# A change to a kernel

A Trainium2 kernel in raw Bass. Each change is traced through the code before it is run; then its result is given, and at the end why.

## The inputs

From the reference program:

~~~python
kernel_name = 'mk_decoder_postln_d1_seqx_r4_bf3e67'
~~~

The reference program's inputs, by name, type and shape:

~~~text
x: float32 [32, 256, 256]
fside_BxSxS_0: float32 [32, 256, 256]
ctx_1024: float32 [32, 77, 256]
mask_Bx16xSxS_bk1: bool [32, 16, 256, 256]
L0_attn_Wqkv: float32 [768, 256]
L0_attn_Wproj: float32 [256, 256]
L0_attn_bproj: float32 [256]
L0_xattn_Wq: float32 [1024, 256]
L0_xattn_bq: float32 [1024]
L0_xattn_Wk: float32 [1024, 256]
L0_xattn_bk: float32 [1024]
L0_xattn_Wgk: float32 [1024, 256]
L0_xattn_bgk: float32 [1024]
L0_xattn_Wv: float32 [1024, 256]
L0_xattn_bv: float32 [1024]
L0_xattn_Wgv: float32 [1024, 256]
L0_xattn_bgv: float32 [1024]
L0_xattn_Wo: float32 [256, 1024]
L0_xattn_bo: float32 [256]
L0_ffn_gate_weight: float32 [8, 256]
L0_ffn_ln_gamma: float32 [256]
L0_ffn_ln_beta: float32 [256]
L0_ffn_wi: float32 [8, 256, 1024]
L0_ffn_wo: float32 [8, 1024, 256]
L0_ffn_conf_w1: float32 [128, 256]
L0_ffn_conf_b1: float32 [128]
L0_ffn_conf_w2: float32 [1, 128]
L0_ffn_conf_b2: float32 [1]
L0_ffn_comp_w: float32 [1, 256]
L0_ffn_comp_b: float32 [1]
~~~

## The kernel

This version passes the check below. Parts that the changes do not touch are left out, as marked.

~~~python
from contextlib import ExitStack
from dataclasses import dataclass
import concourse.bass as bass
from concourse import mybir
ALU = mybir.AluOpType
ACT = mybir.ActivationFunctionType
AX = mybir.AxisListType
F32 = mybir.dt.float32
BF16 = mybir.dt.bfloat16
U8 = mybir.dt.uint8
F32R = mybir.dt.float32r
I32 = mybir.dt.int32
U32 = mybir.dt.uint32
P = 128
B, S, C = 32, 256, 256
TT = S // P
# ... lines 17 to 19 left out
XH, DK = 16, 64
XF = XH * DK
PAIRS = XH // 2
G = 77
NK = S + G
KT_TILES = (P, P, G)
PW = 3 * P
STEPS = XH * TT
E, I = 8, 1024
CAP = 512
ST = CAP // P
IT = I // P
TILES = B * TT
# ... lines 33 to 35 left out
SCALE = DK ** -0.5
NL = LD * HP + HP
# ... lines 38 to 40 left out
GROUPS = [(c, min(GROUP, B * G - c)) for c in range(0, B * G, GROUP)]
# ... lines 42 to 63 left out
def wait(eng, sem, value):
    if not isinstance(value, int) or value > 0:
        eng.wait_ge(sem, value)
# ... lines 67 to 76 left out
def decoder_kernel(nc, io):
    with ExitStack() as keep:
        def dram(name, shape):
            return nc.dram_tensor(name, shape, F32, kind="Internal").ap()
        x2_dram = dram("x2_dram", [B, P, TT, C])
        slots_dram = dram("slots_dram", [E * CAP, C])
        rows_dram = dram("rows_dram", [E * CAP, C])
        consts = keep.enter_context(nc.sbuf_tensor("consts", [P, 3 * P + NL + E], F32))
# ... lines 85 to 87 left out
        gk_dram = dram("gk_dram", [PAIRS, P, B * G])
        gv_dram = dram("gv_dram", [B * G, XF])
# ... lines 90 to 107 left out
def prepare(nc, io, consts, weights, gk_dram, gv_dram):
    with ExitStack() as ctx:
# ... lines 110 to 125 left out
        gk_ps = [ctx.enter_context(nc.psum_tensor(f"gk_ps{i}", [P, 512], F32)) for i in range(OUTS)]
        gv_ps = [ctx.enter_context(nc.psum_tensor(f"gv_ps{i}", [P, 512], F32)) for i in range(OUTS)]
# ... lines 128 to 145 left out
        def value_tiles():
            return [(g, t, rows, c0 + t, i) for g, (c0, size) in enumerate(GROUPS) for t, rows in token_tiles(size)
# ... lines 148 to 151 left out
        def _(sp):
            def load_piece(n):
                wait(sp, stage_split, n - STAGES + 1)
                src = stages[n][0]
                sp.dma_start(stage[:, n % STAGES, 0:src.shape[-1]], src).then_inc(staged[n % STAGES], 16)
            def load_group(g):
                c0, size = GROUPS[g]
                wait(sp, ctx_split, g - 1)
                batches = slice(c0 // G, (c0 + size) // G)
                for k in range(KC):
                    sp.dma_start(ctx_in[:, g % 2, k, 0:size].rearrange("p (b n) -> p b n", n=G),
                                 io["f_t"][batches, :, k, S:NK].rearrange("b p n -> p b n")
# ... lines 164 to 178 left out
            for n, (g, t, rows, token, i) in enumerate(value_tiles()):
# ... lines 180 to 184 left out
                sp.dma_start(gv_dram[token:token + rows, i * 512:i * 512 + 512],
                             weights.gv_out[0:rows, n % OUTS, :]).then_inc(weights.gv_stored[n % OUTS], 16)
# ... lines 187 to 190 left out
        def _(pe):
            def products(out, lhs, rhs):
                for k in range(KC):
                    for i, (x, y) in enumerate(((0, 0), (0, 1), (1, 0))):
                        mm = pe.matmul(out, lhs[x][:, k], rhs[y][:, k], start=(k == 0 and i == 0),
                                       stop=(k == KC - 1 and i == 2))
                return mm
            def part(w, cols):
                return [h[:, :, cols] for h in w]
            def keys(n, g, j):
                size = GROUPS[g][1]
                wait(pe, gk_ready, n - OUTS + 1)
                products(gk_ps[n % OUTS][:, 0:size], part(wgk, slice(j * P, j * P + P)), part(ctx_t[g % 2], slice(0, size))
                         ).then_inc(gk_full, 1)
            def values(n, g, t, rows, i):
                wait(pe, gv_ready, n - OUTS + 1)
                products(gv_ps[n % OUTS][0:rows, :], part(ctx_t[g % 2], slice(t, t + rows)),
# ... lines 208 to 210 left out
            for g in range(len(GROUPS)):
# ... lines 212 to 214 left out
                for j in range(PAIRS):
# ... lines 216 to 218 left out
                    if done < len(tiles) and tiles[done][0] == g:
                        _, t, rows, _, i = tiles[done]
                        values(done, g, t, rows, i)
# ... lines 222 to 226 left out
            for j in range(PAIRS):
                mm = pe.transpose(gk_ps[j // 4][:, j % 4 * P:j % 4 * P + P], v_bias[:, 0, j * P:j * P + P], consts[:, 0:P])
                if j % 4 == 3:
                    mm.then_inc(bv_full, 1)
            pe.wait_ge(bv_ready, 2)
            pe.wait_ge(gv_ready, n_gv)
            for j in range(PAIRS):
                for i, w in enumerate(weights.wo):
                    mm = pe.matmul(gv_ps[0][:, 0:C], bv_rows[:, j, :], w[:, j, :].bitcast(F32), start=(j == 0 and i == 0),
                                   stop=(j == PAIRS - 1 and i == 1))
            mm.then_inc(bo_full, 1)
        @block.scalar
        def _(act):
            def round_piece(n):
                act.wait_ge(staged[n % STAGES], 16 * (n // STAGES) + 16)
                src, halves = stages[n]
                act.activation(halves[0], stage[:, n % STAGES, 0:src.shape[-1]], ACT.Copy).then_inc(stage_rounded, 1)
# ... lines 244 to 252 left out
            for n in range(n_gk):
# ... lines 254 to 256 left out
                wait(act, weights.gk_stored[n % OUTS], 16 * (n // OUTS))
# ... lines 258 to 266 left out
        def _(dve):
            def split_piece(n):
                dve.wait_ge(stage_rounded, n + 1)
                src, halves = stages[n]
                dve.tensor_tensor(halves[1], stage[:, n % STAGES, 0:src.shape[-1]], halves[0].bitcast(F32),
                                  ALU.subtract).then_inc(stage_split, 1)
# ... lines 273 to 275 left out
            dve.tensor_tensor(gv_bias[:, :], v_bias[:, 1, :], v_bias[:, 0, :], ALU.subtract).then_inc(biases_ready, 1)
            dve.tensor_tensor(gk_bias[:, :], weights.col_bias[:, 2, :], weights.col_bias[:, 1, :], ALU.subtract
# ... lines 278 to 281 left out
            for n, (g, t, rows, token, i) in enumerate(value_tiles()):
                dve.wait_ge(gv_full, n + 1)
                wait(dve, weights.gv_stored[n % OUTS], 16 * (n // OUTS))
                dve.tensor_tensor(weights.gv_out[0:rows, n % OUTS, :], gv_ps[n % OUTS][0:rows, :],
                                  gv_bias[0:rows, i * 512:i * 512 + 512], ALU.add).then_inc(gv_ready, 1)
# ... lines 287 to 298 left out
        def _(pool):
            for g, (c0, size) in enumerate(GROUPS):
# ... lines 301 to 309 left out
                pool.tensor_tensor(lo, src, hi.bitcast(F32), ALU.subtract).then_inc(ctx_split, 1)
def attention_and_router(nc, io, consts, weights, weight, gather_at, half_pow, x2_dram, slots_dram, gk_dram, gv_dram):
    with ExitStack() as ctx:
# ... lines 313 to 321 left out
        before = consts[:, P:2 * P]
# ... lines 323 to 327 left out
        x_t_in = sb("x_t_in", [P, KC, S])
        x_t = split("x_t", [P, KC, S])
        x_in = sb("x_in", [P, TT, C])
        f_t_in = sb("f_t_in", [P, KC, S])
        f_t = split("f_t", [P, KC, S])
        mask_in = sb("mask_in", [P, 2, STEPS // 4, S], U8)
        mask_add = sb("mask_add", [P, 4 * RING, NK], BF16)
        e_x = sb("e_x", [P, 4, C])
        lin_q = sb("lin_q", [P, KC, S])
# ... lines 337 to 340 left out
        lin_at = sb("lin_at", [P, KC, S])
# ... lines 342 to 349 left out
        x1_t = split("x1_t", [P, KC, S])
        q_s = sb("q_s", [P, RING, S])
        k_s = sb("k_s", [P, RING, NK])
        v_s = sb("v_s", [P, 3, XF])
        masked = sb("masked", [P, 4, NK])
        low = sb("low", [P, STEPS])
        prob = sb("prob", [P, 4, PW])
        total = sb("total", [P, STEPS])
        inv_total = sb("inv_total", [P, STEPS])
        prob_t = sb("prob_t", [P, 2, 3, S])
        o_t = split("o_t", [P, S])
# ... lines 361 to 367 left out
        tok_t = sb("tok_t", [P, KC, S])
# ... lines 369 to 388 left out
        score = [bank(f"score{i}") for i in range(4)]
        prt = [bank("prt0"), bank("prt1")]
        proj = bank("proj")
# ... lines 392 to 406 left out
        x1_ready, x1_t_full, x1_rounded, x1_split = (
            sem("x1_ready"), sem("x1_t_full"), sem("x1_rounded"), sem("x1_split"))
        x1_bias_ready = sem("x1_bias_ready")
        q_full, q_ready, k_full, k_ready = sem("q_full"), sem("q_ready"), sem("k_full"), sem("k_ready")
        v_full, v_ready = sem("v_full"), sem("v_ready")
        mask_ready, score_full, masked_ready = sem("mask_ready"), sem("score_full"), sem("masked_ready")
# ... lines 413 to 415 left out
        out_full, o_rounded, o_ready = sem("out_full"), sem("o_rounded"), sem("o_ready")
# ... lines 417 to 431 left out
        def plain(t):
            return t.bitcast(F32)
        def periods(eng, period):
            period(-1)
            period(0)
            with eng.Fori(1, B - 1) as p:
                period(p)
            period(B - 1)
            period(B)
        @block.sync
        def _(sp):
            def load_x_t(b):
                wait(sp, x_split, b)
                stand(sp, sp_stood)
                sp.dma_start(x_t_in[:, :, :], batch_of(io["x_t"], b)).then_inc(x_t_loaded, 16)
            def load_x(b):
                wait(sp, z_ready, b)
                stand(sp, sp_stood)
                sp.dma_start(x_in[:, :, :], batch_of(io["x"], b)).then_inc(x_loaded, 16)
            def load_f_t(b):
                wait(sp, f_split, b)
                stand(sp, sp_stood)
                sp.dma_start(f_t_in[:, :, :], batch_of(io["f_t"], b)[:, :, 0:S]).then_inc(f_t_loaded, 16)
            def load_mask(b, u):
                wait(sp, mask_ready, PAIRS * b + 2 * u - 2)
                stand(sp, sp_stood)
                n = STEPS // 4
# ... lines 459 to 464 left out
            def load_grid_keys(b, j):
                wait(sp, score_full, STEPS * b + 4 * (j - RING) + 4)
                stand(sp, sp_stood)
                sp.dma_start(k_s[:, j % RING, S:NK], gk_dram[j][:, bass.ds(b * G, G)]).then_inc(gk_loaded[j % RING], 16)
            def load_grid_values(b, i):
                wait(sp, out_full, PAIRS * b - (0 if i else PAIRS // 2))
                stand(sp, sp_stood)
                cols = slice(i * 512, i * 512 + 512)
                sp.dma_start(v_s[0:G, 2, cols], gv_dram[bass.ds(b * G, G), cols]).then_inc(gv_loaded[i], 16)
            def period(p):
                attend, front, route = parts(p)
# ... lines 476 to 487 left out
                if route:
# ... lines 489 to 503 left out
                if route:
# ... lines 505 to 521 left out
        def _(pe):
            def multiply(out, lhs, rhs, tiles, first=True, last=True, **how):
                if isinstance(lhs, tuple):
# ... lines 525 to 528 left out
                for k in range(tiles):
                    for i, (x, y) in enumerate(terms):
                        at = k * len(terms) + i
                        mm = pe.matmul(out, x[:, k], y[:, k], start=first and at == 0, stop=last and at == n - 1, **how)
                return mm
            def part(x, *index):
                if isinstance(x, tuple):
                    return tuple(h[(slice(None), slice(None)) + index] for h in x)
                return x[(slice(None), slice(None)) + index]
            def transposed(ps, src):
                blocks = [(k, t) for k in range(KC) for t in range(TT)]
                for n, (k, t) in enumerate(blocks):
                    mm = pe.transpose(ps[:, n * P:n * P + P], src[:, t, k * P:k * P + P], ident)
                return mm
            def clear(p, j, k):
                attend, front, route = parts(p)
# ... lines 545 to 547 left out
                if front and (j, k) in ((6, 2), (7, 1)):
                    pe.wait_ge(v_ready, value_at(n, {6: 0, 7: 2}[j]))
                if front and j in (1, 2) and k < 3:
                    pe.wait_ge(feature_ready, 4 * n + 2 * (j - 1) + k)
                if front and (j, k) == (2, 3):
                    pe.wait_ge(lin_kv_ready, n + 1)
                if front and j == 3 and k < 3:
                    pe.wait_ge(lin_a_ready, TT * n + k)
                if front and (j, k) == (4, 1):
                    pe.wait_ge(lin_at_ready, n + 1)
                if front and (j, k) == (5, 1):
                    pe.wait_ge(z_ready, n + 1)
                if front and (j, k) == (6, 1):
                    pe.wait_ge(x1_split, n + 1)
                if route and (j, k) == (4, 3):
                    pe.wait_ge(tok_t_ready, p)
                if route and (j, k) == (5, 2):
                    pe.wait_ge(logit_ready, p)
                if attend and (j, k) == (7, 3):
                    pe.wait_ge(own_rank_ready, p + 1)
            def fill(p, j, k):
                attend, front, _ = parts(p)
                if attend:
                    pe.wait_ge(masked_ready, STEPS * p + 4 * j + k + 1)
                elif front:
                    for i in range(1, j):
                        clear(p, i, k)
# ... lines 575 to 581 stand in the diff
                for t in range(TT):
                    for i in range(2):
                        m = 2 * t + i
                        if m > 0:
                            if j == 0:
                                clear(p - 1, PAIRS - 1, m)
                            else:
                                clear(p, j - 1, m)
# ... lines 590 to 596 stand in the diff
                if j == 0:
                    pe.wait_ge(f_split, b + 1)
                f = slice(j * P, j * P + P)
                multiply(proj[:, 0:S], part(wk, f), f_t, KC).then_inc(k_full, 1)
            def values(b, n, ps):
                t, cols = n // 2, slice(n % 2 * 512, n % 2 * 512 + 512)
                multiply(ps[:, :], part(f_t, slice(t * P, t * P + P)), part(wv, cols), KC).then_inc(v_full, 1)
            def transposes(p, j, m):
                s = STEPS * p + 4 * j + m
                wait(pe, prob_t_ready, s - 1)
                pe.wait_ge(dve_weighted if m % 2 else pool_weighted, STEPS // 2 * p + 2 * j + m // 2 + 1)
                for k in range(3):
                    mm = pe.transpose(prt[m % 2][:, k * P:k * P + P], prob[:, m, k * P:k * P + P], ident)
                mm.then_inc(prt_full, 1)
            def weighted_values(b, j):
                if j % (PAIRS // 2) == 0:
# ... lines 613 to 623 stand in the diff
                if j == 0:
                    wait(pe, o_proj_free, b)
                pe.wait_ge(o_ready, PAIRS * b + j + 1)
                for t in range(TT):
                    mm = multiply(o_proj[:, t * C:t * C + C],
                                  tuple(o[:, t * P:t * P + P].unsqueeze(1) for o in o_t),
                                  tuple(w[:, j:j + 1, :] for w in wo), 1, first=(j == 0 and t == 0),
                                  last=(j == PAIRS - 1), skip_group_check=True)
                if j == PAIRS - 1:
                    mm.then_inc(o_proj_full, 1)
            def others(p, j):
                attend, front, route = parts(p)
                n = p + 1
                if j == 0 and attend:
                    values(p, 1, fill(p, j, 1))
                if j == 1 and front:
                    pe.wait_ge(x_split, n + 1)
                    for t in range(TT):
                        multiply(fill(p, j, 1 + t)[:, :], part(x_t, slice(t * P, t * P + P)),
                                 part(wqkv, slice(C, 3 * C)), KC).then_inc(lin_kv_full, 1)
                if j == 2 and front:
                    for k in range(KC):
                        multiply(fill(p, j, 1 + k)[:, 0:S], part(wqkv, slice(k * P, k * P + P)), x_t, KC
                                 ).then_inc(lin_q_full, 1)
                    ps = fill(p, j, 3)
                    pe.wait_ge(feature_ready, 4 * n + TT)
                    for k in range(KC):
                        for t in range(TT):
                            mm = pe.matmul(ps[:, k * NL:k * NL + NL], lin_k[:, t, k * P:k * P + P], lin_v[:, t, k, :],
                                           start=(t == 0), stop=(t == TT - 1))
                    mm.then_inc(lin_sum_full, 1)
                if j == 3:
                    if front:
                        pe.wait_ge(feature_ready, 4 * n + 4)
                        pe.wait_ge(lin_kv_ready, n + 1)
                        for t in range(TT):
                            ps = fill(p, j, 1 + t)
                            for k in range(KC):
                                mm = pe.matmul(ps[:, k * NL:k * NL + NL], lin_q[:, k, t * P:t * P + P],
                                               lin_kv[:, k, :], start=True, stop=True)
                            mm.then_inc(lin_out_full, 1)
                if j == 4:
# ... lines 666 to 671 left out
                    if route:
# ... lines 673 to 675 left out
                if j == 5:
                    if front:
                        ps = fill(p, j, 1)
                        pe.wait_ge(lin_at_ready, n + 1)
                        for t in range(TT):
                            mm = multiply(ps[:, t * C:t * C + C], lin_at[:, :, t * P:t * P + P], wproj, KC)
                        mm.then_inc(lin_proj_full, 1)
                    if route:
                        ps = fill(p, j, 2)
                        pe.wait_ge(tok_t_ready, p)
                        for t in range(TT):
                            mm = multiply(ps[:, t * E:t * E + E], tok_t[:, :, t * P:t * P + P], wgate, KC)
                        mm.then_inc(logits_full, 1)
                if j == 6 and front:
                    pe.wait_ge(f_split, n + 1)
                    values(n, 0, fill(p, j, 2))
                    ps = fill(p, j, 1)
                    pe.wait_ge(x1_ready, n + 1)
                    transposed(ps, x1).then_inc(x1_t_full, 1)
                if j == 7:
                    if route:
                        ps = fill(p, j, 3)
                        pe.wait_ge(seen_ready, p)
                        pe.matmul(ps[:, 0:TT * E], before, onehot[:, :, :], start=True, stop=False)
                        pe.matmul(ps[:, 0:TT * E], ones, seen[:, :, :], start=False, stop=True).then_inc(rank_full, 1)
                    if front:
                        values(n, 2, fill(p, j, 1))
# ... lines 703 to 708 stand in the diff
                        queries(p, j + 1)
# ... lines 710 to 723 stand in the diff
                        transposes(p, j, 1)
                    if j < PAIRS - 2 and attend:
                        keys(p, j + 2)
                    if j >= PAIRS - 2 and front:
# ... lines 728 to 739 stand in the diff
        @block.scalar
        def _(act):
            def keys(b, j):
                act.wait_ge(k_full, PAIRS * b + j + 1)
                wait(act, score_full, STEPS * b + 4 * (j - RING) + 4)
                act.activation(k_s[:, j % RING, 0:S], proj[:, 0:S], ACT.Copy).then_inc(k_ready, 1)
            def queries(b, j):
                act.wait_ge(q_full, PAIRS * b + j + 1)
                wait(act, score_full, STEPS * b + 4 * (j - RING) + 4)
                act.activation(q_s[:, j % RING, :], proj[:, 0:S], ACT.Identity,
                               bias=col_bias[:, 0, j:j + 1]).then_inc(q_ready, 1)
            def values(b, n, k):
                t, cols = n // 2, slice(n % 2 * 512, n % 2 * 512 + 512)
                act.wait_ge(v_full, value_at(b, n))
                wait(act, out_full, PAIRS * b - (0 if n % 2 else PAIRS // 2))
                act.activation(v_s[:, t, cols], score[k][:, :], ACT.Copy).then_inc(v_ready, 1)
            def exponential(p, j, m):
                s = STEPS * p + 4 * j + m
                c = column(4 * j + m)
                act.wait_ge(masked_ready, s + 1)
                wait(act, prt_full, s - 3)
                act.activation(prob[:, m, 0:NK], masked[:, m, :], ACT.Exp, bias=low[:, c:c + 1], scale=-1.0,
                               accum_out=total[:, c:c + 1]).then_inc(prob_ready, 1)
            def copy_transposed(p, j, m):
                t, i = m // 2, m % 2
                act.wait_ge(prt_full, STEPS * p + 4 * j + m + 1)
                wait(act, out_full, PAIRS * p + j)
                act.activation(prob_t[:, i, :, t * P:t * P + P],
                               prt[m % 2][:, 0:PW].rearrange("p (k q) -> p k q", k=3), ACT.Copy
# ... lines 769 to 775 stand in the diff
                if j == 0 and attend:
                    values(p, 1, 1)
                if j == 1 and front:
                    for t in range(TT):
                        act.wait_ge(lin_kv_full, TT * n + t + 1)
                        act.activation(lin_v[:, t, :, 0:P], score[1 + t][:, C:2 * C].rearrange("p (k c) -> p k c", k=KC),
                                       ACT.Copy)
                        act.activation(e_x[:, t, :], score[1 + t][:, 0:C], ACT.Exp).then_inc(exp_ready, 1)
                if j == 2 and front:
                    for k in range(KC):
                        act.wait_ge(lin_q_full, KC * n + k + 1)
                        act.activation(e_x[:, TT + k, :], score[1 + k][:, 0:S], ACT.Exp).then_inc(exp_ready, 1)
                if j == 4:
                    if attend:
                        values(p, 3, 2)
                    if front:
                        act.wait_ge(lin_t_full, n + 1)
                        act.activation(flat(lin_at), score[1][:, :], ACT.Copy).then_inc(lin_at_ready, 1)
                    if route:
                        act.wait_ge(tok_t_full, p)
                        act.activation(flat(tok_t), score[3][:, :], ACT.Copy).then_inc(tok_t_ready, 1)
                if j == 6:
                    if route:
                        act.wait_ge(rel_ready, p)
                        act.activation(e_rel[:, :, :], rel[:, :, :], ACT.Exp).then_inc(e_rel_ready, 1)
                    if front:
                        values(n, 0, 2)
                        act.wait_ge(x1_t_full, n + 1)
                        act.activation(flat(x1_t[0]), score[1][:, :], ACT.Copy).then_inc(x1_rounded, 1)
                if j == 7 and front:
                    values(n, 2, 1)
# ... lines 807 to 812 stand in the diff
                    if j < PAIRS - 1 and attend:
                        queries(p, j + 1)
                    if j == PAIRS - 1 and front:
                        queries(p + 1, 0)
# ... lines 817 to 826 stand in the diff
                        copy_transposed(p, j, 1)
                    if j < PAIRS - 2 and attend:
                        keys(p, j + 2)
                    if j >= PAIRS - 2 and front:
                        keys(p + 1, j - PAIRS + 2)
                    if attend:
                        copy_transposed(p, j, 2)
                        copy_transposed(p, j, 3)
            act.wait_ge(pool_zeros, 2)
            act.wait_ge(dve_zeros, 1)
            periods(act, period)
        @block.vector
        def _(dve):
            def moments(src, st, m, var, link, ready):
                for t in range(TT):
                    last = dve.bn_stats(st[:, t, :], src[:, t, :])
                link(last)
                stand(dve, dve_stood)
                for t in range(TT):
                    last = dve.bn_aggr(m[:, t, :], st[:, t, :])
                link(last)
                dve.tensor_scalar(var[:, :], m[:, :, 1], EPS_LN, None, ALU.add).then_inc(ready, 1)
            def normalise(dst, src, m, rs, ready):
                for t in range(TT):
                    last = dve.tensor_scalar(dst[:, t, :], src[:, t, :], m[:, t, 0:1], rs[:, t:t + 1],
                                             ALU.subtract, ALU.mult)
                last.then_inc(ready, 1)
            def mask_scores(p, j, m):
                s = STEPS * p + 4 * j + m
                c = column(4 * j + m)
                wait(dve, prob_ready, s - 3)
                if m == 0:
                    dve.wait_ge(mask_ready, PAIRS * p + j + 1)
                dve.wait_ge(score_full, s + 1)
                stand(dve, dve_stood)
                dve.tensor_tensor_reduce(masked[:, m, :], score[m][:, 0:NK], mask_add[:, c % (4 * RING), :], -SCALE,
                                         3e38, ALU.add, ALU.min, low[:, c:c + 1]).then_inc(masked_ready, 1)
            def invert(p, j, m):
                c = column(4 * j + m)
                dve.wait_ge(prob_ready, STEPS * p + 4 * j + m + 1)
                dve.reciprocal(inv_total[:, c:c + 1], total[:, c:c + 1]).then_inc(inv_ready, 1)
            def weigh(p, j, m):
                c = column(4 * j + m)
                dve.wait_ge(inv_ready, STEPS * p + 4 * j + m + 1)
                dve.tensor_scalar(prob[:, m, 0:NK], prob[:, m, 0:NK], inv_total[:, c:c + 1], None,
# ... lines 872 to 878 stand in the diff
                link(dve.tensor_scalar(e_x[:, i, :], e_x[:, i, :], 1.0, None, ALU.min))
                dve.scalar_tensor_tensor(out=dst, in0=ps[:, 0:C], scalar=0.0, in1=e_x[:, i, :],
                                         op0=ALU.max, op1=ALU.add).then_inc(feature_ready, 1)
            def key_features(n, link):
                for t in range(TT):
                    feature(n, t, score[1 + t], lin_k[:, t, :], link)
            def query_features(n, link):
                for k in range(KC):
                    feature(n, TT + k, score[1 + k], lin_q[:, k, :], link)
                dve.wait_ge(lin_sum_full, n + 1)
                for k in range(KC):
                    last = dve.tensor_tensor(lin_kv[:, k, :], score[3][:, k * NL:k * NL + NL], own_head, ALU.mult)
                last.then_inc(lin_kv_ready, 1)
            def linear_out(n, link):
                for t in range(TT):
                    ps = score[1 + t]
                    dve.wait_ge(lin_out_full, TT * n + t + 1)
                    sums = ps[:, 0:KC * NL].rearrange("p (k c) -> p k c", k=KC)
                    link(dve.tensor_scalar(lin_den[:, t, :, :], sums[:, :, P:NL], EPS_LIN, None, ALU.add))
                    link(dve.reciprocal(lin_den[:, t, :, :], lin_den[:, t, :, :]))
                    for k in range(KC):
                        last = dve.tensor_tensor(
                            lin_a[:, t, k * P:k * P + P].rearrange("p (h d) -> p h d", d=LD),
                            ps[:, k * NL:k * NL + P].rearrange("p (h d) -> p h d", d=LD),
                            lin_den[:, t, k, :].unsqueeze(2).to_broadcast([P, HP, LD]), ALU.mult)
                    last.then_inc(lin_a_ready, 1)
            def linear_residual(n, link):
                dve.wait_ge(lin_proj_full, n + 1)
                dve.wait_ge(x_bias_ready, n + 1)
                dve.tensor_tensor(z[:, :, :], score[1][:, :].rearrange("p (t c) -> p t c", t=TT), x_in[:, :, :],
# ... lines 909 to 911 left out
            def linear_norm(n):
                dve.wait_ge(l_rstd_ready, n + 1)
                wait(dve, x1_bias_ready, n)
                normalise(x1, z, l_mv, l_rstd, x1_ready)
            def x1_rest(n):
                dve.wait_ge(x1_rounded, n + 1)
                dve.tensor_tensor(flat(x1_t[1]), score[1][:, :], plain(flat(x1_t[0])), ALU.subtract
# ... lines 919 to 937 left out
            def logits(r, link):
                dve.wait_ge(logits_full, r + 1)
                dve.tensor_copy(logit[:, :, :], score[2][:, 0:TT * E].rearrange("p (t e) -> p t e", e=E)
# ... lines 941 to 946 left out
                dve.tensor_tensor(rel[:, :, :], logit[:, :, :], top[:, :, 0:1].to_broadcast([P, TT, E]),
                                  ALU.subtract).then_inc(rel_ready, 1)
# ... lines 949 to 953 left out
                link(dve.tensor_tensor(onehot[:, :, :], expert_no.unsqueeze(1).to_broadcast([P, TT, E]),
                                       top_f[:, :].unsqueeze(2).to_broadcast([P, TT, E]), ALU.is_equal))
                dve.tensor_tensor(seen[:, 1, :], seen[:, 0, :], onehot[:, 0, :], ALU.add).then_inc(seen_ready, 1)
            def top_weight(r, link):
                dve.wait_ge(e_rel_ready, r + 1)
                link(dve.tensor_reduce(e_sum[:, :], e_rel[:, :, :], AX.X, ALU.add))
                link(dve.reciprocal(p_top[:, :], e_sum[:, :]))
            def slots(r, link):
                dve.wait_ge(rank_full, r + 1)
                dve.tensor_tensor(own_rank[:, :, :], score[3][:, 0:TT * E].rearrange("p (t e) -> p t e", e=E),
                                  onehot[:, :, :], ALU.mult).then_inc(own_rank_ready, 1)
                dve.wait_ge(own_rank_ready, r + 2)
                link(dve.tensor_reduce(rank[:, :], own_rank[:, :, :], AX.X, ALU.add))
                link(dve.tensor_tensor(seen[:, 0, :], seen[:, 1, :], onehot[:, 1, :], ALU.add))
                link(dve.scalar_tensor_tensor(out=kept_rank[:, :], in0=rank[:, :], scalar=float(CAP), in1=rank[:, :],
                                              op0=ALU.is_lt, op1=ALU.mult))
                link(dve.tensor_scalar(beyond[:, :], rank[:, :], float(CAP), float(2 * E * CAP), ALU.is_ge, ALU.mult))
                link(dve.scalar_tensor_tensor(out=slot_f[:, :], in0=top_f[:, :], scalar=float(CAP), in1=kept_rank[:, :],
                                              op0=ALU.mult, op1=ALU.add))
                dve.tensor_tensor(scatter_at[:, :], slot_f[:, :], beyond[:, :], ALU.add).then_inc(scatter_ready, 1)
                link(dve.tensor_copy(gather_at[:, bass.ds(r * TT, TT)], slot_f[:, :]))
                link(dve.scalar_tensor_tensor(out=weight[:, bass.ds(r * TT, TT)], in0=rank[:, :], scalar=float(CAP),
                                              in1=p_top[:, :], op0=ALU.is_lt, op1=ALU.mult))
            def period(p):
                attend, front, route = parts(p)
                if front:
                    link, done = chain(dve, dve_chain, p + 1, CHAIN)
# ... lines 981 to 986 stand in the diff
                        mask_scores(p, j, 2)
                        invert(p, j, 0)
                        mask_scores(p, j, 3)
                    if j == 6 and front:
                        linear_norm(p + 1)
                    if attend:
                        invert(p, j, 1)
                        weigh(p, j, 1)
                        invert(p, j, 2)
                    if route:
                        if j == 1:
                            residual(p - 1, rlink)
                        if j == 2:
                            attended(p - 1, rlink)
                        if j == 3:
                            tokens(p - 1)
                        if j == 6:
                            choice(p - 1, rlink)
                        if j == 7:
                            top_weight(p - 1, rlink)
# ... lines 1007 to 1016 stand in the diff
                        if j == 2:
                            query_features(p + 1, link)
                        if j == 3:
                            linear_out(p + 1, link)
                        if j == 5:
                            linear_residual(p + 1, link)
                        if j == 6:
                            x1_rest(p + 1)
                    if j == 5 and route:
                        logits(p - 1, rlink)
                    if j == 7 and route:
                        slots(p - 1, rlink)
                    if j == 7 and attend and not route:
                        dve.sem_inc(own_rank_ready, 1)
                assert not front or done[0] == CHAIN, done
                assert not route or rdone[0] == ROUTER_CHAIN, rdone
            dve.memset(seen[:, :, :], 0.0).then_inc(dve_zeros, 1)
            dve.wait_ge(dve_zeros, 1)
            periods(dve, period)
        @block.gpsimd
        def _(pool):
            def power(dst, src, ready):
                pool.tensor_tensor(dst[:, :], src[:, :], half_pow[:, :], ALU.pow).then_inc(ready, 1)
            def mask(b, j):
                u = j // 2
                if j % 2 == 0:
                    pool.wait_ge(mask_loaded[u % 2], 16 * (2 * b + u // 2 + 1))
                wait(pool, masked_ready, STEPS * b + 4 * (j - RING) + 4)
                stand(pool, pool_stood)
                slot, half_at = j % RING * 4, j % 2 * 4
                pool.tensor_scalar(mask_add[:, slot:slot + 4, 0:S], mask_in[:, u % 2, half_at:half_at + 4, :], MASKED,
                                   1.0, ALU.mult, ALU.mult).then_inc(mask_ready, 1)
            def split_in(b, src, halves, half_done, ready):
                pool.tensor_copy(halves[0][:, :, :], src).then_inc(half_done, 1)
                pool.wait_ge(half_done, b + 1)
                pool.tensor_tensor(halves[1][:, :, :], src, halves[0][:, :, :].bitcast(F32),
                                   ALU.subtract).then_inc(ready, 1)
            def split_x(b):
                pool.wait_ge(x_t_loaded, 16 * b + 16)
                wait(pool, lin_q_full, KC * b)
                stand(pool, pool_stood)
                split_in(b, x_t_in[:, :, :], x_t, x_rounded, x_split)
            def split_f(b):
                pool.wait_ge(f_t_loaded, 16 * b + 16)
                wait(pool, k_full, PAIRS * b)
                stand(pool, pool_stood)
                split_in(b, f_t_in[:, :, :], f_t, f_rounded, f_split)
            def weigh(p, j, m):
                c = column(4 * j + m)
                pool.wait_ge(inv_ready, STEPS * p + 4 * j + m + 1)
# ... lines 1067 to 1069 left out
            def add_rows(dst, src, n, ready):
                for t in range(TT):
                    last = pool.tensor_tensor(dst[:, t, :], src[:, t, :], row_bias[:, n, :], ALU.add)
                last.then_inc(ready, 1)
            def affine(r):
                pool.wait_ge(normed_ready, r + 1)
                for n, op in ((2, ALU.mult), (3, ALU.add)):
                    for t in range(TT):
                        last = pool.tensor_tensor(tok[:, t, :], tok[:, t, :], row_bias[:, n, :], op)
# ... lines 1079 to 1091 left out
            def period(p):
                attend, front, route = parts(p)
                n = p + 1
                for j in range(PAIRS):
# ... lines 1096 to 1105 left out
                    if j == 1:
# ... lines 1107 to 1109 left out
                        if route:
                            pool.wait_ge(var_ready, p)
                            power(rstd, var_eps, rstd_ready)
                    if j == 2:
                        if attend:
                            pool.wait_ge(x1_ready, p + 1)
                            wait(pool, o_proj_free, p)
                            add_rows(x1_bias, x1, 1, x1_bias_ready)
                        if route:
                            pool.wait_ge(r_var_ready, p)
                            power(r_rstd, r_var, r_rstd_ready)
                    if j == 3 and route:
# ... lines 1122 to 1126 left out
                    if j == 7 and route:
# ... lines 1128 to 1131 left out
            pool.memset(mask_add[:, :, S:NK], 0.0)
# ... lines 1133 to 1136 left out
            pool.wait_ge(scattered, 32 * B)
def parts(p):
    if not isinstance(p, int):
        return True, True, True
    return 0 <= p < B, p + 1 < B, p >= 1
# ... lines 1142 to 1147 left out
def half(i):
    return slice(i * DK, i * DK + DK)
def is_zero(b):
    return isinstance(b, int) and b == 0
def batch_of(ap, b, rows=slice(None)):
    return ap[bass.ds(b, 1), :, rows, :].rearrange("b p r c -> p (b r) c")
def experts(nc, io, consts, slots_dram, rows_dram):
    with ExitStack() as ctx:
# ... lines 1156 to 1172 left out
        rows = sb("rows", [P, ST, C])
        ps_t = [ctx.enter_context(nc.psum_tensor(f"ps_t{i}", [P, 512], F32)) for i in range(2)]
        ps_h = [ctx.enter_context(nc.psum_tensor(f"ps_h{i}", [P, 512], F32)) for i in range(2)]
        ps_o = [ctx.enter_context(nc.psum_tensor(f"ps_o{i}", [P, 512], F32)) for i in range(2)]
# ... lines 1177 to 1183 left out
        o_full, o_ready = sem("o_full_e"), sem("o_ready_e")
# ... lines 1185 to 1205 left out
        def _(sp):
            def load(g, i):
                e = 2 * g + i
                wait(sp, t_full, KC * (e - 2) + KC)
                wait(sp, weight_split, PIECES * (e - 2) + PIECES)
# ... lines 1211 to 1214 left out
            def store(g, i):
                e = 2 * g + i
                sp.wait_ge(o_ready, 2 * e + 2)
                stand(sp, e_stood)
                sp.dma_start(batch_of(row_tiles, e), rows[:, :, :]).then_inc(rows_stored, 16)
# ... lines 1220 to 1232 left out
        def _(pe):
            def products(out, lhs, rhs, first, last):
                terms = [(lhs[0], rhs[0]), (lhs[0], rhs[1]), (lhs[1], rhs[0])]
                for n, (x, y) in enumerate(terms):
                    mm = pe.matmul(out, x, y, start=first and n == 0, stop=last and n == 2)
                return mm
            def transposes(g, i):
                pe.wait_ge(slots_loaded[i], 16 * g + 16)
                for k in range(KC):
                    for t in range(ST):
                        mm = pe.transpose(ps_t[k][:, t * P:t * P + P], slots_in[i][:, t, k * P:k * P + P], ident)
                    mm.then_inc(t_full, 1)
            def expert(g, i, last):
# ... lines 1246 to 1248 left out
                for f in range(IT):
                    wait(pe, gelu_ready, IT * e + f - 1)
                    for k in range(KC):
                        mm = products(ps_h[f % 2][:, :], [w[:, k, f * P:f * P + P] for w in wi[i]],
                                      [x[:, k, :] for x in slots_t], k == 0, k == KC - 1)
                    mm.then_inc(h_full, 1)
# ... lines 1255 to 1257 left out
                for v in range(ST // 2):
                    wait(pe, o_ready, 2 * e + v - 1)
                    for u in (2 * v, 2 * v + 1):
                        for f in range(IT):
                            if u == 0:
                                pe.wait_ge(hidden_split, IT * e + f + 1)
                            mm = products(ps_o[v][:, (u % 2) * C:(u % 2) * C + C],
                                          [h[:, f, u * P:u * P + P] for h in hidden],
                                          [w[:, f, :] for w in wo[i]], f == 0, f == IT - 1)
                    mm.then_inc(o_full, 1)
# ... lines 1268 to 1270 left out
        def _(act):
            def weight(g, i, n):
# ... lines 1273 to 1275 left out
                act.activation(hi, src, ACT.Copy).then_inc(weight_rounded, 1)
            def slots(g, i):
                for k in range(KC):
                    act.wait_ge(t_full, KC * (2 * g + i) + k + 1)
                    act.activation(slots_t[0][:, k, :], ps_t[k][:, :], ACT.Copy).then_inc(slots_rounded, 1)
            def expert(g, i, last):
                e = 2 * g + i
                for f in range(IT):
                    wait(act, hidden_split, IT * e + f - 1)
# ... lines 1285 to 1287 left out
                    act.activation(hidden[0][:, f, :], gelu[:, f % 2, :], ACT.Copy).then_inc(hidden_rounded, 1)
# ... lines 1289 to 1297 left out
        def _(dve):
            def plain(t):
                return t.bitcast(F32)
            def weight(g, i, n):
                dve.wait_ge(weight_rounded, PIECES * (2 * g + i) + n + 1)
                src, hi, lo = piece(i, n)
                dve.tensor_tensor(lo, src, plain(hi), ALU.subtract).then_inc(weight_split, 1)
            def slots(g, i):
                for k in range(KC):
                    dve.wait_ge(slots_rounded, KC * (2 * g + i) + k + 1)
                    dve.tensor_tensor(slots_t[1][:, k, :], ps_t[k][:, :], plain(slots_t[0][:, k, :]),
                                      ALU.subtract).then_inc(slots_split, 1)
            def expert(g, i, last):
                e = 2 * g + i
                for f in range(IT):
                    dve.wait_ge(hidden_rounded, IT * e + f + 1)
                    dve.tensor_tensor(hidden[1][:, f, :], gelu[:, f % 2, :], plain(hidden[0][:, f, :]),
                                      ALU.subtract).then_inc(hidden_split, 1)
# ... lines 1316 to 1319 left out
                for v in range(ST // 2):
                    dve.wait_ge(o_full, 2 * e + v + 1)
                    wait(dve, rows_stored, 16 * e)
                    dve.tensor_copy(rows[:, 2 * v:2 * v + 2, :],
                                    ps_o[v][:, :].rearrange("p (t c) -> p t c", t=2)).then_inc(o_ready, 1)
# ... lines 1325 to 1328 left out
def combine(nc, io, weight, gather_at, half_pow, x2_dram, rows_dram):
    R = 4
    with ExitStack() as ctx:
# ... lines 1332 to 1356 left out
        def rings(eng, batch):
            for i in range(R):
                batch(0, i, i)
            with eng.Fori(1, B // R) as g:
# ... lines 1361 to 1363 left out
        def _(sp):
            def load(g, i, b):
                wait(sp, y_ready, b - R + 1)
# ... lines 1367 to 1374 left out
            with sp.Fori(1, B // R) as g:
# ... lines 1376 to 1378 left out
            for i in range(R):
                store(B // R - 1, i, B - R + i)
            for i in range(R):
                sp.wait_ge(stored[i], 16 * (B // R))
        @block.gpsimd
        def _(pool):
            last_slot = pool.to_reg(E * CAP - 1)
            def gather(g, i, b):
                pool.wait_ge(at_ready, b + 1)
                wait(pool, y_ready, b - R + 1)
# ... lines 1389 to 1402 left out
            with pool.Fori(1, B // R) as g:
# ... lines 1404 to 1406 left out
            for b in (B - 2, B - 1):
                power(b % R, b)
        @block.scalar
        def _(act):
            def batch(g, i, b):
                act.wait_ge(offset_ready, b + 1)
                wait(act, stored[i], 16 * g)
# ... lines 1414 to 1419 left out
        def _(dve):
# ... lines 1421 to 1423 left out
            def front(g, i, b):
# ... lines 1425 to 1427 left out
                wait(dve, res_ready, b - R + 1)
                for t in range(TT):
                    last = dve.scalar_tensor_tensor(out=y[:, i, t, :], in0=got[:, i, t, :], scalar=w[:, i, t:t + 1],
# ... lines 1431 to 1458 left out
            with dve.Fori(1, B // R - 1) as g:
                ring(g)
            ring(B // R - 1, last=True)
            for b in (B - 2, B - 1):
                back(b % R, b)
def _layout(a):
# ... lines 1465 to 1470 left out
    def on_all_partitions(*rows):
        return np.broadcast_to(np.stack(rows)[None], (P, len(rows), rows[0].shape[0]))
# ... lines 1473 to 1479 left out
    out = {
        "consts": consts,
        "x": x.reshape(B, TT, P, C).transpose(0, 2, 1, 3),
        "x_t": batch_channels_first(x),
        "f_t": np.concatenate([batch_channels_first(f["fside_BxSxS_0"]), batch_channels_first(f["ctx_1024"])], axis=3),
        "mask": mask.reshape(B, XH, TT, P, S).transpose(0, 3, 1, 2, 4).reshape(B, P, STEPS, S),
# ... lines 1486 to 1501 left out
def kernel(**inputs):
# ... lines 1503 to 1509 left out
    io["out"] = nc.dram_tensor("out", (B, P, TT, C), F32, kind="ExternalOutput").ap()
# ... lines 1511 to 1513 left out
    return np.ascontiguousarray(out.transpose(0, 2, 1, 3)).reshape(B, S, C)
~~~

## The check

Each version is built for the chip and then run in the instruction-level simulator with its race detector on. The run must end, and the outputs must be finite and agree with the reference within bounds. A version can fail by a data race, a semaphore race, a deadlock, NaN or inf, wrong values, a read of memory that it has not written, or a refusal by the build. The simulator fills memory that was never written with NaN and refuses most reads of bytes that still belong to an earlier tile. The race detector takes semaphore waits and drains, with what follows from them, as order. Queue order serves between TensorE's matmuls and transposes, except in the row-tile case below; on another engine it does not order a compute instruction's write after an earlier compute instruction's read, whatever the distance. It also counts as data races, when nothing orders them, two engines on one PSUM bank and 32-partition quadrant, reads included; two matmuls from different row tiles of one tiling mode into one bank and quadrant; and two Pool instructions in which different Q7 cores both read or both write the same 16 partitions, the cores being counted from each operand's start partition. A wait on an engine's compute instruction covers its earlier compute instructions. Most reads of SBUF or PSUM bytes last written under another tensor's name are refused, padding included.

## Change 1, to the kernel above

~~~diff
--- before.py
+++ after.py
@@ -575,7 +575,6 @@
                 return score[k]
             def scores(p, j):
                 wait(pe, masked_ready, STEPS * p + 4 * j)
-                wait(pe, o_ready, PAIRS * p + j - 1)
                 pe.wait_ge(k_ready, PAIRS * p + j + 1)
                 pe.wait_ge(q_ready, PAIRS * p + j + 1)
                 pe.wait_ge(gk_loaded[j % RING], 16 * (PAIRS // RING * p + j // RING + 1))
@@ -590,7 +589,7 @@
                         pe.matmul(score[m][:, 0:NK], q_s[half(i), j % RING, t * P:t * P + P],
                                   k_s[half(i), j % RING, :], start=True, stop=True).then_inc(score_full, 1)
             def queries(b, j):
-                pe.wait_ge(k_ready, PAIRS * b + j + 1)
+                wait(pe, o_ready, PAIRS * b + j - 1)
                 multiply(proj[:, 0:S], part(wq, slice(j * P, j * P + P)), x1_t, KC).then_inc(q_full, 1)
             def keys(b, j):
                 wait(pe, q_ready, PAIRS * b + j)
@@ -613,11 +612,12 @@
                     pe.wait_ge(v_ready, value_at(b, 3 if j else 2))
                     pe.wait_ge(gv_loaded[1 if j else 0], 16 * b + 16)
                 pe.wait_ge(prob_t_ready, STEPS * b + 4 * j + 4)
+                pe.wait_ge(k_ready, PAIRS * b + min(j + 3, PAIRS + 2))
                 for k in range(3):
                     rows = KT_TILES[k]
                     for i in range(2):
                         h = 2 * j + i
-                        mm = pe.matmul(score[0][half(i), 0:S], v_s[0:rows, k, h * DK:h * DK + DK],
+                        mm = pe.matmul(proj[half(i), S:2 * S], v_s[0:rows, k, h * DK:h * DK + DK],
                                        prob_t[0:rows, i, k, :], start=(k == 0), stop=(k == 2))
                 mm.then_inc(out_full, 1)
             def output(b, j):
@@ -703,6 +703,10 @@
             def period(p):
                 attend, front, route = parts(p)
                 for j in range(PAIRS):
+                    if j == 0 and route:
+                        weighted_values(p - 1, PAIRS - 1)
+                    if j > 0 and attend:
+                        weighted_values(p, j - 1)
                     if attend:
                         scores(p, j)
                     if j < PAIRS - 1 and attend:
@@ -710,14 +714,6 @@
                     if j == PAIRS - 1 and front:
                         pe.wait_ge(x1_split, p + 2)
                         queries(p + 1, 0)
-                    if attend:
-                        pe.wait_ge(masked_ready, STEPS * p + 4 * j + 1)
-                    if j == 0 and route:
-                        if not attend:
-                            pe.wait_ge(o_ready, PAIRS * p - 1)
-                        weighted_values(p - 1, PAIRS - 1)
-                    if j > 0 and attend:
-                        weighted_values(p, j - 1)
                     others(p, j)
                     if attend:
                         transposes(p, j, 0)
@@ -728,12 +724,11 @@
                         keys(p + 1, j - PAIRS + 2)
                     if attend:
                         transposes(p, j, 2)
+                        transposes(p, j, 3)
                     if j == 0 and route:
                         output(p - 1, PAIRS - 1)
                     if j > 0 and attend:
                         output(p, j - 1)
-                    if attend:
-                        transposes(p, j, 3)
             pe.wait_ge(pool_zeros, 2)
             pe.wait_ge(dve_zeros, 1)
             periods(pe, period)
@@ -769,7 +764,7 @@
                                ).then_inc(prob_t_ready, 1)
             def round_output(b, j):
                 act.wait_ge(out_full, PAIRS * b + j + 1)
-                act.activation(o_t[0][:, :], score[0][:, 0:S], ACT.Copy).then_inc(o_rounded, 1)
+                act.activation(o_t[0][:, :], proj[:, S:2 * S], ACT.Copy).then_inc(o_rounded, 1)
             def others(p, j):
                 attend, front, route = parts(p)
                 n = p + 1
@@ -807,6 +802,10 @@
             def period(p):
                 attend, front, route = parts(p)
                 for j in range(PAIRS):
+                    if j == 0 and route:
+                        round_output(p - 1, PAIRS - 1)
+                    if j > 0 and attend:
+                        round_output(p, j - 1)
                     if attend:
                         exponential(p, j, 0)
                         exponential(p, j, 1)
@@ -817,10 +816,6 @@
                     if attend:
                         exponential(p, j, 2)
                         exponential(p, j, 3)
-                    if j == 0 and route:
-                        round_output(p - 1, PAIRS - 1)
-                    if j > 0 and attend:
-                        round_output(p, j - 1)
                     others(p, j)
                     if attend:
                         copy_transposed(p, j, 0)
@@ -872,7 +867,7 @@
                                   ALU.mult).then_inc(dve_weighted, 1)
             def output_rest(b, j):
                 dve.wait_ge(o_rounded, PAIRS * b + j + 1)
-                dve.tensor_tensor(o_t[1][:, :], score[0][:, 0:S], plain(o_t[0][:, :]), ALU.subtract
+                dve.tensor_tensor(o_t[1][:, :], proj[:, S:2 * S], plain(o_t[0][:, :]), ALU.subtract
                                   ).then_inc(o_ready, 1)
             def feature(n, i, ps, dst, link):
                 dve.wait_ge(exp_ready, 4 * n + i + 1)
@@ -981,6 +976,10 @@
                 if route:
                     rlink, rdone = chain(dve, dve_router_chain, p - 1, ROUTER_CHAIN)
                 for j in range(PAIRS):
+                    if j == 0 and route:
+                        output_rest(p - 1, PAIRS - 1)
+                    if j > 0 and attend:
+                        output_rest(p, j - 1)
                     if attend:
                         mask_scores(p, j, 0)
                         mask_scores(p, j, 1)
@@ -1007,10 +1006,6 @@
                     if attend:
                         invert(p, j, 3)
                         weigh(p, j, 3)
-                    if j == 0 and route:
-                        output_rest(p - 1, PAIRS - 1)
-                    if j > 0 and attend:
-                        output_rest(p, j - 1)
                     if front:
                         if j == 1:
                             key_features(p + 1, link)
~~~

### Trace

1. The hunks in order.
- PE `scores`: drops the `o_ready` wait (count `PAIRS * p + j - 1`).
- PE `queries`: its `k_ready` wait becomes `wait(pe, o_ready, PAIRS * b + j - 1)`. It writes `proj[:, 0:S]`.
- PE `weighted_values`: adds a `k_ready` wait of `PAIRS * b + min(j + 3, PAIRS + 2)`. Its output moves from `score[0]` to `proj[half(i), S:2 * S]`.
- PE `period`: `weighted_values` moves ahead of `scores`, and its `masked_ready` and tail `o_ready` waits go. `transposes(p, j, 3)` moves before `output`.
- ACT: `round_output` reads `proj[:, S:2 * S]` and moves to the head of step j.
- DVE: `output_rest` reads the same columns and moves to the head of step j.

2. Operand legality. `proj = bank("proj")` is sliced like the `score` banks. Columns 256 to 511 of a 512-column bank exist: 2 KiB holds 512 fp32 values. An output of 64 partitions starting at 0 or 64 is the shape used before in `score[0]`. Legal.

3. Accumulation bits. Could the `start` of `queries` or `keys` clear the bits of an open group in `proj`? The Trainium skill's PSUM page says `first_mm` clears bits over the whole bank in the written quadrants, not the data. Inside `weighted_values` only matmuls of i=0 (partitions 0-63) and i=1 (64-127) interleave, in different quadrants. `keys` and `queries` are issued wholly before or after. The same page has MATMULs start and complete in program order. Closed.

4. `scores` without the `o_ready` wait. Bank `score[0]` now has only `mask_scores(p, j-1, 0)` as its reader, and `wait(pe, masked_ready, STEPS * p + 4 * j)` covers that. The visible calls to `fill` use k of 1, 2 and 3. Closed.

5. `o_t`. At step j ACT writes `o_t[0]` for j-1, after `out_full` of `weighted_values(p, j-1)`. PE issued `output(p, j-2)` at the end of step j-1, before that matmul, so the wait covers its reads. That `output` waited for `o_ready` of j-2, which covers the DVE read. Closed.

6. `prob_t` and `transposes(p, j, 3)`. It waits for `prob_t_ready` s-1 = 4j+2 within the period, which is `copy_transposed(p, j, 1)`; ACT does that before `keys`. `copy_transposed` waits for `out_full` 8p+j, the preceding `weighted_values`. No cycle here.

7. `proj` in a middle period, p=5, step j=3. `weighted_values(5, 2)` waits for `k_ready` 40+5=45, which is `keys(5, 4)`, issued at step 2. `queries(5, 4)` then waits for `o_ready` 40+3=43, which is the output of index 2. So DVE's read ends before the write, and ACT's read in `round_output` precedes it through `o_rounded`. `keys(5, 5)` waits for `q_ready` 45, covering `queries(5, 4)`. At step 0, `weighted_values(4, 7)` waits for `k_ready` 32+10=42, covering `keys(5, 1)`. The order of `queries` after the ACT read of `keys` therefore now comes only from the wait inside `weighted_values`.

8. Where is `weighted_values` not called? In period(-1), `parts(-1)` gives attend False, front True, route False. So neither `if j == 0 and route` nor `if j > 0 and attend` fires. PE runs:
- j=6: `others(-1, 6)`, then `keys(0, 0)`, which writes `proj[:, 0:S]` and increments `k_full`.
- j=7: `pe.wait_ge(x1_split, p + 2)`, that is 1, then `queries(0, 0)`.
In `queries(0, 0)` the new wait has value 0+0-1 = -1, and `wait` issues only for `value > 0`. The old line waited for `k_ready` 1.

9. Does `x1_split` >= 1 cover ACT's read of `proj` in `keys(0, 0)`? ACT reads it in `act.activation(k_s[:, j % RING, 0:S], proj[:, 0:S], ACT.Copy)`. At j=6 ACT runs `others` first, with `values(n, 0, 2)` and the copy that increments `x1_rounded`, and `keys(p + 1, 0)` after that. DVE's `x1_rest` waits for `x1_rounded`, so `x1_split` carries only ACT work before the `keys` copy. `scores` is not run. No printed wait on PE between the two matmuls follows that copy. The write of `queries(0, 0)` and the read of `keys(0, 0)` are unordered, on the same columns of one bank. Queue order on PE does not help with ACT's read. A write-after-read race and a PSUM bank conflict.

10. The next trip, period(0), j=0: route is False (`p >= 1`), so `weighted_values` is again absent. `scores(0, 0)` waits for `k_ready` 1 and `q_ready` 1; `queries(0, 1)` has wait value 0, which is skipped. `keys(0, 1)` was issued at period(-1), j=7, and its copy makes `k_ready` 2. The `clear` at j=7 and m=1 waits for `v_ready`, from ACT's `values(n, 2, 1)`, which ACT runs before `keys(0, 1)`. Nothing printed awaits the second copy. The same race again.

11. The tail: `min(j + 3, PAIRS + 2)` never cuts, as j=7 gives 10. For b=31, `keys(32, ...)` needs front, which is False at p=31 (`p + 1 < B`). ACT's `keys` then gives 8*32 = 256 increments of `k_ready`. `weighted_values(31, 6)` waits for 248+9 = 257, and `weighted_values(31, 7)` for 258. No printed line supplies these increments, so PE would stop at period 31, step 7. That is a hang, but some 32 periods after the access in step 9.

12. ACT and DVE heads. `round_output(p, j-1)` waits for `out_full`, whose PE producer needs `prob_t_ready` and `k_ready` of step j-1, both issued earlier by ACT. DVE's `output_rest` waits for `o_rounded`. No earlier cycle before the tail.

13. Two faults stand. The unordered `proj` access in the prologue does not depend on the schedule and is met in period(-1). The unreachable `k_ready` count is certain too, but comes in the last attended period. With the race detector on, the forecast is a data race between PE's `queries(0, 0)` and ACT's `keys(0, 0)` in `proj`; the alternative is the hang, if the race goes unreported.

Verdict before the run: it fails with a data race (chance of passing: 2 in 100).

### Result

The version failed with a data race.

~~~text
PsumBankConflict: PSUM bank conflict (core 0): PE WRITE(proj) and the earlier Activation READ(proj) both use PSUM bank 6, partitions 0-31, and nothing orders them: the earlier instruction is Activation instruction #120 and engine PE is only synchronized with Activation instructions through #119.
Prior Instruction I-3610 : ACT Activation wait:S[k_full]>=1 out=[dt.float32@k_s_set:[[666, 128], [1, 256]]] in=[dt.float32@proj_set:[[512, 128], [1, 256]], 0, 1, 0] func=ActivationFunctionType.Copy  update:S[k_ready]++1
Current Instruction I-1744 :  PE Matmult wait:S[x1_split]>=1 out=[dt.float32@proj_set:[[512, 128], [1, 256]]] in=[dt.float32r@x1_t_hi_set:[[512, 128], [1, 256]], dt.float32r@wq_hi_set:[[2048, 128], [1, 128]]] start_tensor_calc=True stop_tensor_calc=False tile_size=(128, 128) tile_position=(0, 0) 
~~~

## Trying a fix

Step 9 found this: Activation #120, I-3610, is the `keys(0, 0)` copy, and PE's I-1744, `queries(0, 0)`, carries only `x1_split`>=1, reaching #119. `queries` must wait for `k_ready` again beside `o_ready`; this mends step 10 too. Step 11's tail needs capped `k_ready`, plus `q_ready` for `queries(31, 7)`.

~~~diff
--- before.py
+++ after.py
@@ -590,4 +590,5 @@
                                   k_s[half(i), j % RING, :], start=True, stop=True).then_inc(score_full, 1)
             def queries(b, j):
+                pe.wait_ge(k_ready, PAIRS * b + j + 1)
                 wait(pe, o_ready, PAIRS * b + j - 1)
                 multiply(proj[:, 0:S], part(wq, slice(j * P, j * P + P)), x1_t, KC).then_inc(q_full, 1)
@@ -613,5 +614,6 @@
                     pe.wait_ge(gv_loaded[1 if j else 0], 16 * b + 16)
                 pe.wait_ge(prob_t_ready, STEPS * b + 4 * j + 4)
-                pe.wait_ge(k_ready, PAIRS * b + min(j + 3, PAIRS + 2))
+                pe.wait_ge(k_ready, PAIRS * b + (j + 3 if parts(b)[1] else min(j + 3, PAIRS)))
+                pe.wait_ge(q_ready, PAIRS * b + min(j + 2, PAIRS))
                 for k in range(3):
                     rows = KT_TILES[k]
~~~

Each `queries` now follows the last `keys` copy, in the prologue too. In the last attended batch `k_ready` stops at 256, which ACT reaches, and `q_ready` 256 orders `weighted_values(31, 6)` after the last `queries` copy. `output(31, 6)` waits for `o_ready` 255 before `weighted_values(31, 7)`. All new counts are produced in earlier steps, so no cycle appears. The remaining risk is the SP order in left-out lines, with `weighted_values` now ahead of `scores`. Chance of passing: 88 in 100.

The patched version passed the check.

The run confirms that the patched version ends with right values under the race detector; it was not run on a chip. The patch cures the fault. "plus `q_ready`" is false as a need: `prob_t_ready` in `weighted_values(31, 6)` counts `copy_transposed(31, 6, 3)`, which ACT issues after its `queries(31, 7)` copy. That added wait is redundant, and no run tested either hunk alone. The forecast's doubt over SP rests on left-out lines.

## Why change 1 failed

The rule that decides is the check's: two engines on one PSUM bank and quadrant need an order, and queue order on PE gives none against ACT's read. Before the change, `pe.wait_ge(k_ready, PAIRS * b + j + 1)` in `queries` gave it.

The second fault, in the tail, was not shown by a run: a wait for at least a count must not pass the total of increments.

A chip could be harmed: `queries` follows `keys` directly on PE. The Trainium skill's PSUM page says an overlap raises `PSUM_COLLISION` and corrupts the read; a write ahead of the read would put query data into `k_s`.

The trace in hindsight. The forecast was right. Step 9, built on the skipped wait of step 8, decided it. The last sentence of step 7 is false in its "only": `o_ready` 43 comes from `output_rest(5, 2)`, which waits for ACT's `round_output(5, 2)`, issued after the `keys(5, 4)` copy, so in a middle period the new wait in `queries` orders that copy too. Recounted: the wait value 0+0-1 = -1; in step 7 the counts 45, 43 and 42; in step 11, 2 + 31*8 + 6 = 256 increments against 257 and 258.

The patched version lacks the tail hang of step 11, since its count is capped at 256; that hang itself was not run. The race of step 10, `queries(0, 1)` against the second `keys` copy, was not run either; the restored wait asks for `k_ready` 2 there. Step 2 takes the width of `proj` from a `bank` definition that is left out, and step 4 covers only the visible `fill` calls.

To carry over. When a wait is moved from one helper into another, evaluate it in the prologue and last period, where the other helper is skipped, where `wait` drops values of zero or less, or where a run-ahead count passes the total of increments.
